# A change to a kernel

A Trainium2 kernel in raw Bass. Each change is traced through the code before it is run; then its result is given, and at the end why.

## The inputs

From the reference program:

~~~python
kernel_name = 'mk_early_fusion_embed_d1_tok_img256_r4_a2ace6'
~~~

The reference program's inputs, by name, type and shape:

~~~text
x: float32 [8, 64, 64, 64]
x_txt: int32 [8, 128]
L0_tok_Wq: float32 [64, 64]
L0_tok_bq: float32 [64]
L0_tok_Wk: float32 [64, 64]
L0_tok_bk: float32 [64]
L0_tok_Wv: float32 [64, 64]
L0_tok_bv: float32 [64]
L0_tok_Wo: float32 [64, 64]
L0_tok_bo: float32 [64]
L0_txt_shared_embedding: float32 [12504, 64]
L0_txt_hash_weights_table: float32 [25000, 2]
L0_attn_Wf: float32 [64, 512]
L0_attn_Uf: float32 [128, 512]
L0_attn_bf: float32 [512]
L0_attn_Wb: float32 [64, 512]
L0_attn_Ub: float32 [128, 512]
L0_attn_bb: float32 [512]
L0_attn_Wd: float32 [256, 512]
L0_attn_Ud: float32 [128, 512]
L0_attn_bd: float32 [512]
L0_attn_Wo: float32 [128, 64]
L0_attn_bo: float32 [64]
L0_ffn_attention_mask: float32 [8, 1, 1, 1024]
L0_ffn_wr: float32 [64, 1]
L0_ffn_br: float32 [1]
L0_ffn_w1: float32 [64, 256]
L0_ffn_b1: float32 [256]
L0_ffn_w2: float32 [256, 64]
L0_ffn_b2: float32 [64]
~~~

## The kernel

This version passes the check below. Parts that the changes do not touch are left out, as marked.

~~~python
from contextlib import ExitStack
import concourse.bass as bass
from concourse import mybir
F32 = mybir.dt.float32
F16 = mybir.dt.float16
BF16 = mybir.dt.bfloat16
I32 = mybir.dt.int32
ALU = mybir.AluOpType
ACT = mybir.ActivationFunctionType
AX = mybir.AxisListType
B, D, W = 8, 64, 64
GS, NH = 8, 8
T_IMG, T_TXT = (W // GS) ** 2, 128
# ... lines 14 to 16 left out
STRIPS = W // GS
SC = GS * B
TOK = T * B
CH_T = 16
CC = CH_T * B
CHUNKS = T // CH_T
TXT_CHUNKS = T_TXT // CH_T
IMG_CHUNKS = T_IMG // CH_T
HALF = T // 2
KEEP = max(1, int(0.5 * T)) - 1
EPS = 1e-5
# ... lines 28 to 32 left out
H_SCALE = 2.0 ** 15
U_SCALE = 2.0 ** 4
X_SCALE = 2.0 ** 12
W_SCALE = H_SCALE * U_SCALE / X_SCALE
SEED_SCALE = 2.0 ** 5
SEED_IDENT = H_SCALE * U_SCALE / SEED_SCALE
Z_ACT = 0.5 / (H_SCALE * U_SCALE)
NEG = -30000.0
ROOT_MAGIC = float(0x5f3759df)
GELU_C, GELU_S = 0.044715, 0.7978845608028654
PA = {}
_at = 0
for _name, _n in (("ident", 128), ("wq", 128), ("wk", 128), ("headmask", 16), ("bq", 1), ("res0", D), ("res1", D),
                  ("Uf", 512), ("Ub", 512), ("Wx2", 1024),
                  ("Ud", 512), ("Wd0", 512), ("Wd1", 512), ("bd", 4), ("Wo", D), ("w2a", 128), ("w2b", 128), ("b2", 1),
                  ("before", HALF)):
# ... lines 49 to 55 stand in the diff
    PB[_name] = (_at, _at + _n)
    _at += _n
PB_N = _at
# ... lines 59 to 63 left out
PC_N = _at
BUFS = 4
EARLY = 2
BLOCKS = PAIRS * 4
def build(nc, xg, xt, ids, table, hashw, packa, packb, packc, biasx, maskc, out):
    with ExitStack() as ctx:
        def sb(name, shape, dt=F32):
            return ctx.enter_context(nc.sbuf_tensor(name, shape, dt))
        def psum(name):
            return ctx.enter_context(nc.psum_tensor(name, [128, 512], F32))
        def sem(name):
            return ctx.enter_context(nc.semaphore(name))
        ca = sb("ca", [128, PA_N])
        cb = sb("cb", [65, PB_N])
        cc = sb("cc", [D, PC_N])
        bw = sb("bw", [128, 2 * 512])
        mk = sb("mk", [2, 640], F16)
        def A(name, rows=128):
            return ca[0:rows, PA[name][0]:PA[name][1]]
        def Bc(name, rows=D):
            return cb[0:rows, PB[name][0]:PB[name][1]]
        def Cc(name):
            return cc[:, PC[name][0]:PC[name][1]]
        X = sb("X", [128, BUFS, BLOCKS * 128])
# ... lines 88 to 91 left out
        qm = sb("qm", [128, 512])
        qk = sb("qk", [128, 512])
# ... lines 94 to 110 left out
        hidx = sb("hidx", [128, 2 * B], I32)
        widx = sb("widx", [128, B], I32)
        emb = sb("emb", [128, 2, TXT_CHUNKS, D])
        hwt = sb("hwt", [128, TXT_CHUNKS, 2])
        txt = sb("txt", [128, TXT_CHUNKS, D])
        sqT = sb("sqT", [D, T_IMG * B])
        spread = sb("spread", [128, T_IMG * B])
        xs = sb("xs", [128, T_IMG * B])
# ... lines 119 to 129 stand in the diff
        WC = sb("WC", [128, 2 * 512], F16)
        ident16 = sb("ident16", [128, 128], F16)
        Ua = sb("Ua", [128, 3 * 512], F16)
        Ul = sb("Ul", [128, 3 * 512], F16)
        Wda = sb("Wda", [128, 2 * 512], F16)
        Wdl = sb("Wdl", [128, 2 * 512], F16)
        G = [sb(f"G{d}", [128, 2, 5, B]) for d in range(2)]
# ... lines 137 to 139 left out
        ha = [sb(f"ha{d}", [128, B], F16) for d in range(2)]
        hb = [sb(f"hb{d}", [128, B], F16) for d in range(2)]
        zc = sb("zc", [128, 32])
        zcs = [sb(f"zcs{p}", [128, 32], F16) for p in range(2)]
        hist = sb("hist", [128, CC])
        sq = sb("sq", [D, CC])
        cen = sb("cen", [D, CC])
        var, var_nh, rstd, rt, ru, three_half = [sb(n, [128, 1]) for n in ("var", "var_nh", "rstd", "rt", "ru", "three_half")]
        xn = sb("xn", [65, CC])
        h2 = sb("h2", [D, CC])
# ... lines 150 to 161 left out
        ones16 = sb("ones16", [HALF, 2], BF16)
        keep = sb("keep", [128, CHUNKS])
        fin = sb("fin", [128, CHUNKS, D])
# ... lines 165 to 172 stand in the diff
            "zgfi zo gates ogate prod cell osc tanhc ha hfull hb".split())}
# ... lines 174 to 188 stand in the diff
            if count > 0:
                queue.wait_ge(semaphore, count)
# ... lines 191 to 196 left out
        def txt_cols(tile, rows, j):
            return tile[rows, T_IMG * B + j * 512:T_IMG * B + j * 512 + 512]
# ... lines 199 to 213 stand in the diff
        def own(i):
            return wrow[0:HALF, i * HALF * B:(i + 1) * HALF * B].rearrange("p (t b) -> p t b", b=B)
        def rival(j, n):
            return wcol[:, 8 * j:8 * j + 8].rearrange("p (o b) -> p o b", o=1).broadcast_to([HALF, n, B])
# ... lines 218 to 229 left out
        def _(sp):
            def pixels(n):
                after(sp, S["qsum"], n - BUFS + 1)
                after(sp, S["score_mm"], n - BUFS + 1)
                sp.dma_start(X[:, n % BUFS, :], xg[n]).then_inc(s_xg[n % BUFS], 16)
            def pixel_rows(n):
                after(sp, S["y_mm"], n - BUFS + 1)
                sp.dma_start(XT[:, n % BUFS, :], xt[n]).then_inc(s_xt[n % BUFS], 16)
            sp.dma_start(idx_i[:, :], ids).then_inc(s_ids, 16)
            sp.dma_start(ca[:, 0:PA_STRIP], packa[:, 0:PA_STRIP]).then_inc(s_ca, 16)
            pixels(0)
            sp.dma_start(mk[:, :], maskc).then_inc(s_mask, 16)
            sp.wait_ge(S["memset"], 1)
# ... lines 243 to 276 stand in the diff
                ins.then_inc(S["hash"], 1)
                pool.wait_ge(S["hash"], done[0])
            def rest(val, m):
                h_(pool.tensor_scalar(hq[:, :], val, 1.0 / m, None, ALU.mult))
                h_(pool.tensor_scalar(hm[:, :], hq[:, :], -float(m), None, ALU.mult))
                h_(pool.tensor_tensor(val, val, hm[:, :], ALU.add))
# ... lines 283 to 301 left out
            h_(pool.tensor_scalar(hp[:, :], hp[:, :], float(HASH_IC), None, ALU.add))
            for k in range(2):
                c = slice(k * B, k * B + B)
                h_(pool.tensor_tensor(hx[:, c], hp[:, c], idf[:, :], ALU.subtract))
                h_(pool.tensor_tensor(hx[:, c], hx[:, c], small[:, :], ALU.mult))
            h_(pool.tensor_tensor(hp[:, :], hp[:, :], hx[:, :], ALU.subtract))
# ... lines 308 to 357 stand in the diff
                    for m, (o, a, b, op) in enumerate(((rt, rstd, rstd, ALU.mult), (ru, rt, var_nh, ALU.mult),
                                                       (rt, ru, three_half, ALU.add), (rstd, rt, rstd, ALU.mult))):
                        if 4 * r + m > 0:
                            pool.wait_ge(S["newton"], k * 12 + (4 * r + m))
                        pool.tensor_tensor(o[:, :], a[:, :], b[:, :], op).then_inc(S["newton"], 1)
# ... lines 363 to 367 left out
        def _(pe):
            def mm(o, l, r, start=True, stop=True):
                return pe.matmul(o, l, r, start=start, stop=stop, skip_group_check=True)
# ... lines 371 to 404 left out
            def sums_out(n):
# ... lines 406 to 408 left out
                for j in range(4):
                    last = pe.transpose(p_x0[:, j * 128:j * 128 + 128], yrow[:, j * 128:j * 128 + 128], A("ident"))
                last.then_inc(S["yt_mm"], 1)
            def attn_out(n):
# ... lines 413 to 419 left out
                for q in range(4):
                    last = mm(zB[0:D, 0:64], M2[:, q * 64:q * 64 + 64], ysb[:, q * 64:q * 64 + 64], start=False)
                last.then_inc(S["o_mm"], 1)
            def value_out_weights():
                pe.wait_ge(s_cc, 16)
                for half in range(2):
                    mm(p_x1[half * D:half * D + D, 0:256], Cc("wv"), Cc("woh")[:, half * 256:half * 256 + 256], start=True)
                mm(p_x1[0:D, 256:257], Cc("wo"), Cc("bv"), start=False).then_inc(S["m2_mm"], 1)
            def centre(c0, c1, o):
# ... lines 429 to 457 stand in the diff
                    query_key(i + 2)
                if 0 <= i + 1 < STRIPS:
                    probs_out(i + 1)
                if 0 <= i + 2 < STRIPS:
# ... lines 462 to 467 stand in the diff
                    query(i + 3)
                if i == -1:
                    value_out_weights()
                if 0 <= i + 1 < STRIPS:
# ... lines 472 to 474 left out
                if i == 4:
                    pe.wait_ge(s_cb, 16)
                    pe.wait_ge(S["m2"], 1)
                    pe.wait_ge(S["btok"], 1)
# ... lines 479 to 501 stand in the diff
                return o_bank[d][:, 0:B] if g == 3 else z_bank[d][:, g * B:g * B + B]
            def seed(rows, t):
                pe.wait_ge(L["gates"][0], t + 1)
                for part in range(2):
                    mm(zA[:, 0:24], ident16[:, :], rows(part)[:, 0:24], start=(part == 0))
                pe.wait_ge(L["ogate"][0], t + 1)
# ... lines 508 to 519 left out
            def recur(d, net, t):
                def high(g):
                    for part in (Ua, Ul):
                        mm(z(g, d), U(part, net, g), ha[d][:, :], start=False)
                def low(g):
# ... lines 525 to 529 left out
                for g in range(3):
                    last = low(g)
                last.then_inc(L["zgfi"][d], 1)
                low(3).then_inc(L["zo"][d], 1)
            def enc_body(c, ahead, extra=None):
                for u in range(CH_T):
                    t = c * CH_T + u
# ... lines 537 to 546 stand in the diff
            pe.wait_ge(S["bias_lo"], 2)
            pe.wait_ge(S["ua"], 2)
            pe.wait_ge(S["ul"], 2)
            pe.wait_ge(S["h1"], STRIPS)
            pe.wait_ge(S["tt_copy"], 2)
# ... lines 552 to 558 stand in the diff
            enc_body(CHUNKS - 1, False)
# ... lines 560 to 567 stand in the diff
                for d in range(2):
                    c = slice(d * 512 + g * 128, d * 512 + g * 128 + 128)
                    for part, state in ((Wda, ha), (Wdl, ha), (Wda, hb)):
                        last = mm(p_t[:, 8 * g:8 * g + 8], part[:, c], state[d][:, :],
                                  start=(g == 0 and d == 0 and part is Wda and state is ha))
            last.then_inc(S["lat"], 1)
# ... lines 574 to 634 left out
        def _(act):
# ... lines 636 to 652 left out
            def sums(n):
# ... lines 654 to 656 left out
                for j in range(4):
                    last = act.activation(yrow[:, j * 128:j * 128 + 128], zA[:, j * 128:j * 128 + 128], ACT.Copy,
                                          scale=rsum[:, n % 2, j:j + 1])
                last.then_inc(S["yrow"], 1)
            def sums_up(n):
                act.wait_ge(S["yt_mm"], n + 1)
                after(act, S["o_mm"], n)
                for half in range(2):
                    last = act.copy(ysb[half * D:half * D + D, :].rearrange("c (q e n) -> c e q n", q=4, e=2)[:, 0, :, :],
                                    p_x0[UP, :].rearrange("c (n m) -> c m n", m=16)[:, 4 * half:4 * half + 4, :])
                last.then_inc(S["ys_up"], 1)
            def scaled(dst, src, n, scale, done):
                act.activation(g_block(dst, n), g_block(src, n), ACT.Copy, scale=2.0 * scale).then_inc(done, 1)
                act.activation(fio_blocks(dst, n), fio_blocks(src, n), ACT.Copy, scale=scale).then_inc(done, 1)
            def squares(q, c0, c1, o):
                act.wait_ge(S["cen"], q)
                act.activation(sqT[:, c0 * CC:c1 * CC], o[0:D, c0 * CC:c1 * CC], ACT.Square).then_inc(S["sq"], 1)
            def roots(q, c0, c1, o):
# ... lines 675 to 685 stand in the diff
            scaled(WC[DOWN, :], bw[DOWN, :], 2, W_SCALE, S["bias_hi"])
# ... lines 687 to 694 stand in the diff
                    probs(i + 1)
                if i == -1:
# ... lines 697 to 703 stand in the diff
                    exps(i + 2)
                if i == 4:
                    squares(1, 0, EARLY, p_cen)
# ... lines 707 to 728 stand in the diff
                act.activation(G[d][:, par, 1:4, :], z_bank[d][:, 0:3 * B].rearrange("p (g b) -> p g b", g=3), ACT.Tanh,
                               scale=Z_ACT).then_inc(L["gates"][d], 1)
                act.wait_ge(L["zo"][d], t + 1)
                act.activation(G[d][:, par, 4, :], o_bank[d][:, 0:B], ACT.Tanh, scale=Z_ACT).then_inc(L["ogate"][d], 1)
                act.wait_ge(L["cell"][d], t + 1)
                act.activation(tc[d], G[d][:, 1 - par, 0, :], ACT.Tanh, scale=0.5).then_inc(L["tanhc"][d], 1)
            def enc_body(c, extra=None):
# ... lines 736 to 744 stand in the diff
                if u == 1:
                    act.wait_ge(S["fcen"], k + 1)
                    act.activation(sq[:, :], p_small[0:D, 0:CC], ACT.Square).then_inc(S["fsq"], 1)
                    act.copy(cen[:, :], p_small[0:D, 0:CC]).then_inc(S["cenc"], 1)
                elif u == 7:
# ... lines 750 to 773 left out
        def _(v):
# ... lines 775 to 798 left out
            def sums_down(n):
                v.wait_ge(S["yt_mm"], n + 1)
                after(v, S["o_mm"], n)
                for half in range(2):
                    last = v.tensor_copy(
                        ysb[half * D:half * D + D, :].rearrange("c (q e n) -> c e q n", q=4, e=2)[:, 1, :, :],
                        p_x0[DOWN, :].rearrange("c (n m) -> c m n", m=16)[:, 8 + 4 * half:12 + 4 * half, :])
                last.then_inc(S["ys_down"], 1)
            def tokens(n):
                v.wait_ge(S["o_mm"], n + 1)
                for e in range(2):
                    last = v.tensor_scalar(
                        h1T[:, n * SC:n * SC + SC].rearrange("d (j g p e) -> d e j p g", j=4, g=2, e=2)[:, e, :, :, :],
# ... lines 812 to 867 stand in the diff
                                       ALU.subtract).then_inc(done, 1)
                v.scalar_tensor_tensor(fio_blocks(dst, n), fio_blocks(src, n), scale, fio_blocks(high, n), ALU.mult,
                                       ALU.subtract).then_inc(done, 1)
            v.wait_ge(s_ca, 16)
            v.tensor_scalar(bq64[:, :], A("bq"), float(GS * GS), None, ALU.mult).then_inc(S["consts"], 1)
            v.tensor_scalar(hms[:, :], A("headmask"), float(D // NH) ** -0.5 / (GS * GS), None, ALU.mult).then_inc(S["consts"], 1)
            v.wait_ge(S["consts"], 2)
# ... lines 875 to 882 stand in the diff
                    sums_down(i)
                if i + 3 < STRIPS:
# ... lines 885 to 888 left out
                elif i == -1:
                    v.wait_ge(S["m2_mm"], 1)
                    v.wait_ge(S["m2"], 1)
                    v.tensor_scalar(btok[:, :], p_x1[0:D, 256:257], Cc("bo"), None, ALU.add).then_inc(S["btok"], 1)
                if i == 0:
# ... lines 894 to 930 stand in the diff
                                       ALU.mult).then_inc(L["prod"][d], 1)
            def cell(d, t, par):
                v.wait_ge(L["prod"][d], t + 1)
                v.scalar_tensor_tensor(G[d][:, 1 - par, 0, :], prod[d][:, 0, :], 0.5, prod[d][:, 1, :], ALU.mult,
                                       ALU.add).then_inc(L["cell"][d], 1)
# ... lines 936 to 942 left out
                v.tensor_tensor(ha[d][:, :], osc[d][:, :], tc[d], ALU.mult).then_inc(L["ha"][d], 1)
# ... lines 944 to 946 left out
                v.tensor_tensor(hb[d][:, :], h_out, ha[d][:, :], ALU.subtract).then_inc(L["hb"][d], 1)
            def enc_body(c, ahead, extra=None):
                for u in range(CH_T):
                    t, par = c * CH_T + u, u % 2
                    state_high(0, t, H[0][:, :])
                    products(1, t, par)
                    state_low(0, t, H[0][:, :])
# ... lines 954 to 960 stand in the diff
                    state_low(1, t, H[1][:, :])
# ... lines 962 to 971 stand in the diff
            v.wait_ge(S["lat"], 1)
            v.scalar_tensor_tensor(zc[:, :].rearrange("p (g b) -> p g b", g=4), p_t[:, 0:32].rearrange("p (g b) -> p g b", g=4),
                                   SEED_SCALE / (H_SCALE * U_SCALE),
                                   A("bd").rearrange("p (g o) -> p g o", o=1).broadcast_to([128, 4, B]), ALU.mult,
                                   ALU.add).then_inc(S["zc"], 1)
# ... lines 977 to 980 left out
            v.tensor_copy(zcs[0][:, :], zc[:, :]).then_inc(S["zcs"], 1)
            v.wait_ge(S["zcs"], 1)
            v.tensor_tensor(zcs[1][:, :], zc[:, :], zcs[0][:, :], ALU.subtract).then_inc(S["zcs"], 1)
# ... lines 984 to 990 left out
                    v.tensor_scalar(var[:, :], p_a[:, 0:1], EPS, None, ALU.add).then_inc(S["varp"], 1)
# ... lines 992 to 1001 left out
                    v.tensor_tensor(xn[0:D, :], p_a[0:D, CC:2 * CC], cen[:, :], ALU.mult).then_inc(S["xn"], 1)
                elif u == 6:
                    v.wait_ge(S["xn"], k + 1)
                    v.tensor_tensor(parts[0:D, :], h2[:, :], xn[0:D, :], ALU.add).then_inc(S["at"], 1)
# ... lines 1006 to 1030 left out
                        v.tensor_copy(hist[:, 0:B], H[0][:, :]).then_inc(S["first_h"], 1)
# ... lines 1032 to 1161 left out
~~~

## The check

Each version is built for the chip and then run in the instruction-level simulator with its race detector on. The run must end, and the outputs must be finite and agree with the reference within bounds. A version can fail by a data race, a semaphore race, a deadlock, NaN or inf, wrong values, a read of memory that it has not written, or a refusal by the build. The simulator fills memory that was never written with NaN and refuses most reads of bytes that still belong to an earlier tile.

## Change 1, to the kernel above

~~~diff
--- before.py
+++ after.py
@@ -49,7 +49,7 @@
     PA[_name] = (_at, _at + _n)
     _at += _n
 PA_N = _at
-PA_STRIP, PA_ENC = PA["Uf"][0], PA["Ud"][0]
+PA_STRIP, PA_ENC, PA_DEC = PA["Uf"][0], PA["Ud"][0], PA["bd"][0]
 PB = {}
 _at = 0
 for _name, _n in (("center", 128), ("mean", 128), ("boA", 1), ("w1", 256), ("wr", 128)):
@@ -119,11 +119,10 @@
         vcol, vhalf, rcol, rtmp = [sb(n, [128, IMG_CHUNKS]) for n in ("vcol", "vhalf", "rcol", "rtmp")]
         txtn = sb("txtn", [128, TXT_CHUNKS, D])
         txt2 = sb("txt2", [128, TXT_CHUNKS, 2, D])
-        txt_hi = sb("txt_hi", [128, TXT_CHUNKS, D], F16)
         txt_sq = sb("txt_sq", [128, TXT_CHUNKS, D])
-        tmean, tscale = [sb(n, [128, TXT_CHUNKS]) for n in ("tmean", "tscale")]
-        tvar, tv_nh, troot, tr1, tr2, t_three = [sb(n, [128, TXT_CHUNKS + EARLY]) for n in (
-            "tvar", "tv_nh", "troot", "tr1", "tr2", "t_three")]
+        tmean, tssq = [sb(n, [128, TXT_CHUNKS]) for n in ("tmean", "tssq")]
+        tvar, tv_nh, troot, tr2 = [sb(n, [128, TXT_CHUNKS + EARLY]) for n in ("tvar", "tv_nh", "troot", "tr2")]
+        irt, iru, i_three = [sb(n, [128, IMG_CHUNKS - EARLY]) for n in ("irt", "iru", "i_three")]
         XK = sb("XK", [128, TOK], F16)
         XC = sb("XC", [128, TOK], F16)
         WK = sb("WK", [128, 2 * 512], F16)
@@ -165,8 +164,8 @@
         zA, zB, p_small, p_a, p_b, p_x0, p_x1, p_t = [psum(n) for n in (
             "zA", "zB", "p_small", "p_a", "p_b", "p_x0", "p_x1", "p_t")]
         p_x = [p_x0, p_x1]
-        s_ca, s_ce, s_cd, s_cb, s_cc, s_bias, s_mask, s_ids = [sem("s_" + n) for n in (
-            "ca", "ce", "cd", "cb", "cc", "bias", "mask", "ids")]
+        s_ca, s_ce, s_cd, s_cl, s_cb, s_cc, s_bias, s_mask, s_ids = [sem("s_" + n) for n in (
+            "ca", "ce", "cd", "cl", "cb", "cc", "bias", "mask", "ids")]
         s_xg = [sem(f"s_xg{i}") for i in range(BUFS)]
         s_xt = [sem(f"s_xt{i}") for i in range(BUFS)]
         L = {n: [sem(f"s_{n}{d}") for d in range(2)] for n in (
@@ -174,15 +173,13 @@
         S = {n: sem("s_" + n) for n in (
             "consts qsum q_mm qm k_mm qk score_mm negmax exp rsum pt_mm pt y_mm yrow yt_mm ys_up ys_down o_mm h1 "
             "m2_mm m2 btok ident16 wk wc ua ul bias_hi bias_lo "
-            "cen sq var root bc_mm xs xk_img x_img xk_txt x_txt hash hidx gath txt tt_mm tt_copy small_w memset "
-            "tsum tmean tcen tsq tvar tseed tnewton tscale txtn tn_mm spread first_h ud_hi ud_lo lat zc zcs "
-            "f_mm h2 fcen fsq cenc fvar varp vseed newton fbc xn "
+            "cen sq var root bc_mm xs xk_img x_img xk_txt x_txt hash hidx gath_late gath_early txt tt_mm tt_copy small_w memset "
+            "tmul tsum tmean tcen tsq tssq tvar tnewton txtn tn_mm spread first_h ud_hi ud_lo lat zc zcs "
+            "iseed inewton f_mm h2 fcen fsq cenc fvar varp vseed newton fbc xn "
             "r_mm wrow u_mm usq uin uin2 uth ug y2_mm bt at ab_mm ab wc_mm wcol equal beats pool_beats rank keep fin out"
         ).split()}
         block = ctx.enter_context(nc.Block())
-        WEIGHT_PIECES = 8
-        ROOTS = 13
-        NEWTON = 12
+        TEXT_NEWTON = 9
         STEADY = range(-3, STRIPS)
         UP, DOWN = slice(0, D), slice(D, 128)
         def after(queue, semaphore, count):
@@ -199,15 +196,10 @@
         tt_bank = (p_small, p_a)
         tn_bank = (p_t, p_b)
         p_cen = p_x1
-        def decoder_weights(k):
-            if k < 2:
-                c = ((0, 128), (128, 512))[k]
-                return (A("Ud")[:, c[0]:c[1]], Ua[:, 1024 + c[0]:1024 + c[1]], Ul[:, 1024 + c[0]:1024 + c[1]],
-                        U_SCALE * (2 - k))
-            m, c = (k - 2) // 3, ((0, 128), (128, 320), (320, 512))[(k - 2) % 3]
-            at = PA["Wd0"][0] + m * 512
-            return (ca[:, at + c[0]:at + c[1]], Wda[:, m * 512 + c[0]:m * 512 + c[1]],
-                    Wdl[:, m * 512 + c[0]:m * 512 + c[1]], U_SCALE * (2 if (k - 2) % 3 == 0 else 1))
+        LATE = range(EARLY, IMG_CHUNKS)
+        def decoder_weights(part):
+            return ((A("Ud"), Ua[:, 1024:1536], Ul[:, 1024:1536], 1),
+                    (ca[:, PA["Wd0"][0]:PA["Wd1"][1]], Wda[:, :], Wdl[:, :], 2))[part]
         tc = [p_x[d][:, B:2 * B] for d in range(2)]
         z_bank = (zA, p_a)
         o_bank = (zB, p_small)
@@ -243,34 +235,24 @@
             for row in (D, D + 32):
                 sp.dma_start(bw[row:row + 1, :], biasx).then_inc(s_bias, 16)
             pixels(1)
+            sp.dma_start(ca[:, PA_STRIP:PA_ENC], packa[:, PA_STRIP:PA_ENC]).then_inc(s_ce, 16)
             sp.dma_start(cc[:, :], packc).then_inc(s_cc, 16)
             pixel_rows(0)
+            pixels(2)
+            sp.dma_start(ca[:, PA_ENC:PA_DEC], packa[:, PA_ENC:PA_DEC]).then_inc(s_cd, 16)
             sp.dma_start(cb[:, :], packb).then_inc(s_cb, 16)
-            for n in range(2, STRIPS):
+            pixel_rows(1)
+            for n in range(3, STRIPS):
                 pixels(n)
                 pixel_rows(n - 1)
-                if n == STRIPS - 1:
-                    sp.dma_start(ca[:, PA_STRIP:PA_ENC], packa[:, PA_STRIP:PA_ENC]).then_inc(s_ce, 16)
             pixel_rows(STRIPS - 1)
-            sp.dma_start(ca[:, PA_ENC:PA_N], packa[:, PA_ENC:PA_N]).then_inc(s_cd, 16)
+            sp.dma_start(ca[:, PA_DEC:PA_N], packa[:, PA_DEC:PA_N]).then_inc(s_cl, 16)
             store(sp, 0)
             store(sp, 2)
             sp.wait_ge(S["out"], 16 * CHUNKS // STORE_CHUNKS)
         @block.gpsimd
         def _(pool):
             pool.memset(bw[:, :], 0.0).then_inc(S["memset"], 1)
-            for d in range(2):
-                pool.memset(G[d][:, :, 0:4, :], 0.0).then_inc(L["gates"][d], 1)
-                pool.memset(G[d][:, :, 4, :], 0.0).then_inc(L["ogate"][d], 1)
-                pool.memset(ha[d][:, :], 0.0).then_inc(L["ha"][d], 1)
-                pool.memset(hb[d][:, :], 0.0).then_inc(L["hb"][d], 1)
-            pool.memset(three_half[:, :], 1.5).then_inc(S["memset"], 1)
-            pool.memset(t_three[:, :], 1.5).then_inc(S["memset"], 1)
-            pool.memset(ones16[:, :], 1.0).then_inc(S["memset"], 1)
-            pool.wait_ge(S["memset"], 4)
-            pool.memset(xn[64:65, :], 1.0).then_inc(S["memset"], 1)
-            pool.memset(XC[DOWN, :], X_SCALE).then_inc(S["memset"], 1)
-            pool.wait_ge(S["memset"], 6)
             done = [0]
             def h_(ins):
                 done[0] += 1
@@ -308,50 +290,63 @@
             pool.tensor_copy(hidx[:, :], hp[:, :]).then_inc(S["hidx"], 1)
             pool.tensor_scalar(widx[:, :], idf[:, :], float(VOCAB - 1), None, ALU.min).then_inc(S["hidx"], 1)
             pool.wait_ge(S["hidx"], 2)
-            for k in range(TXT_CHUNKS):
+            for k in reversed(range(TXT_CHUNKS)):
+                landed = S["gath_late"] if k >= TXT_CHUNKS // 2 else S["gath_early"]
                 for h in range(2):
                     pool.indirect_dma_start(
                         out=emb[:, h, k, :], out_offset=None, in_=table,
                         in_offset=bass.IndirectOffsetOnAxis(ap=hidx[:, h * B + k:h * B + k + 1], axis=0)
-                    ).then_inc(S["gath"], 16)
+                    ).then_inc(landed, 16)
                 pool.indirect_dma_start(
                     out=hwt[:, k, :], out_offset=None, in_=hashw,
                     in_offset=bass.IndirectOffsetOnAxis(ap=widx[:, k:k + 1], axis=0)
-                ).then_inc(S["gath"], 16)
-            pool.wait_ge(S["gath"], 3 * TXT_CHUNKS * 16)
-            for h in range(2):
-                pool.tensor_tensor(emb[:, h, :, :], emb[:, h, :, :],
-                                   hwt[:, :, h:h + 1].broadcast_to([128, TXT_CHUNKS, D]), ALU.mult).then_inc(S["txt"], 1)
-            pool.wait_ge(S["txt"], 2)
-            pool.tensor_tensor(txt[:, :, :], emb[:, 0, :, :], emb[:, 1, :, :], ALU.add).then_inc(S["txt"], 1)
-            def each(ap):
-                return ap[:, 0:TXT_CHUNKS].rearrange("p (b o) -> p b o", o=1).broadcast_to([128, TXT_CHUNKS, D])
-            pool.wait_ge(S["tsum"], 1)
-            pool.tensor_scalar(tmean[:, :], tmean[:, :], 1.0 / D, None, ALU.mult).then_inc(S["tmean"], 1)
-            pool.wait_ge(S["tmean"], 1)
-            pool.tensor_tensor(txtn[:, :, :], txt[:, :, :], each(tmean), ALU.subtract).then_inc(S["tcen"], 1)
-            pool.wait_ge(S["tcen"], 1)
-            pool.tensor_tensor(txt_sq[:, :, :], txtn[:, :, :], txtn[:, :, :], ALU.mult).then_inc(S["tsq"], 1)
-            pool.wait_ge(S["tseed"], 1)
-            for r in range(3):
-                for m, (o, a, b, op) in enumerate(((tr1, troot, troot, ALU.mult), (tr2, tr1, tv_nh, ALU.mult),
-                                                   (tr1, tr2, t_three, ALU.add), (troot, tr1, troot, ALU.mult))):
-                    pool.tensor_tensor(o[:, :], a[:, :], b[:, :], op).then_inc(S["tnewton"], 1)
-                    pool.wait_ge(S["tnewton"], 4 * r + m + 1)
-            pool.tensor_scalar(tscale[:, :], troot[:, 0:TXT_CHUNKS], X_SCALE, None, ALU.mult).then_inc(S["tscale"], 1)
-            pool.wait_ge(S["tscale"], 1)
-            pool.tensor_tensor(txt2[:, :, 1, :], txtn[:, :, :], each(tscale), ALU.mult).then_inc(S["txtn"], 1)
-            pool.wait_ge(S["txtn"], 1)
-            pool.tensor_copy(txt_hi[:, :, :], txt2[:, :, 1, :]).then_inc(S["txtn"], 1)
-            pool.wait_ge(S["txtn"], 2)
-            pool.tensor_copy(txt2[:, :, 0, :], txt_hi[:, :, :]).then_inc(S["txtn"], 1)
-            pool.tensor_tensor(txt2[:, :, 1, :], txt2[:, :, 1, :], txt_hi[:, :, :], ALU.subtract).then_inc(S["txtn"], 1)
-            pool.wait_ge(s_cd, 16)
+                ).then_inc(landed, 16)
+            half = TXT_CHUNKS // 2
+            def text_centred(n, j):
+                c = slice(j * half, j * half + half)
+                def each(ap):
+                    return ap[:, c].rearrange("p (b o) -> p b o", o=1).broadcast_to([128, half, D])
+                for h in range(2):
+                    pool.tensor_tensor(emb[:, h, c, :], emb[:, h, c, :],
+                                       hwt[:, c, h:h + 1].broadcast_to([128, half, D]), ALU.mult).then_inc(S["tmul"], 1)
+                pool.wait_ge(S["tmul"], 2 * n + 2)
+                pool.tensor_tensor(txt[:, c, :], emb[:, 0, c, :], emb[:, 1, c, :], ALU.add).then_inc(S["txt"], 1)
+                pool.wait_ge(S["tsum"], n + 1)
+                pool.tensor_scalar(tmean[:, c], tmean[:, c], 1.0 / D, None, ALU.mult).then_inc(S["tmean"], 1)
+                pool.wait_ge(S["tmean"], n + 1)
+                pool.tensor_tensor(txtn[:, c, :], txt[:, c, :], each(tmean), ALU.subtract).then_inc(S["tcen"], 1)
+                pool.wait_ge(S["tcen"], n + 1)
+                pool.tensor_tensor(txt_sq[:, c, :], txtn[:, c, :], txtn[:, c, :], ALU.mult).then_inc(S["tsq"], 1)
+            pool.wait_ge(S["gath_late"], 3 * half * 16)
+            text_centred(0, 1)
+            for d in range(2):
+                pool.memset(G[d][:, :, 0:4, :], 0.0).then_inc(L["gates"][d], 1)
+                pool.memset(G[d][:, :, 4, :], 0.0).then_inc(L["ogate"][d], 1)
+                pool.memset(ha[d][:, :], 0.0).then_inc(L["ha"][d], 1)
+                pool.memset(hb[d][:, :], 0.0).then_inc(L["hb"][d], 1)
+            pool.memset(three_half[:, :], 1.5).then_inc(S["memset"], 1)
+            pool.memset(i_three[:, :], 1.5).then_inc(S["memset"], 1)
+            pool.memset(ones16[:, :], 1.0).then_inc(S["memset"], 1)
+            pool.memset(xn[:, :], 1.0).then_inc(S["memset"], 1)
+            pool.memset(XC[:, :], X_SCALE).then_inc(S["memset"], 1)
+            pool.wait_ge(S["gath_early"], 3 * half * 16)
+            text_centred(1, 0)
+            pool.wait_ge(s_cl, 16)
             pool.tensor_scalar(A("bd")[:, 1:4], A("bd")[:, 1:4], SEED_SCALE, None, ALU.mult).then_inc(S["small_w"], 1)
             pool.tensor_scalar(A("bd")[:, 0:1], A("bd")[:, 0:1], 2.0 * SEED_SCALE, None, ALU.mult).then_inc(S["small_w"], 1)
             pool.tensor_scalar(A("Wo"), A("Wo"), 1.0 / H_SCALE, None, ALU.mult).then_inc(S["small_w"], 1)
             for w in ("w2a", "w2b"):
                 pool.tensor_scalar(A(w), A(w), 0.5, None, ALU.mult).then_inc(S["small_w"], 1)
+            late = rcol[:, EARLY:IMG_CHUNKS]
+            pool.wait_ge(S["memset"], 6)
+            pool.wait_ge(S["iseed"], 3)
+            for r in range(3):
+                for m, (o, a, b, op) in enumerate(((irt[:, :], late, late, ALU.mult),
+                                                   (iru[:, :], irt[:, :], vhalf[:, EARLY:IMG_CHUNKS], ALU.mult),
+                                                   (irt[:, :], iru[:, :], i_three[:, :], ALU.add),
+                                                   (late, irt[:, :], late, ALU.mult))):
+                    pool.tensor_tensor(o, a, b, op).then_inc(S["inewton"], 1)
+                    pool.wait_ge(S["inewton"], 4 * r + m + 1)
             def newton(k):
                 pool.wait_ge(S["vseed"], k + 1)
                 for r in range(3):
@@ -429,29 +424,28 @@
                 mm(o[:, c0 * CC:c1 * CC], Bc("center"), h1T[:, c0 * CC:c1 * CC]).then_inc(S["cen"], 1)
             def variances(c0, c1, o):
                 for k in range(c0, c1):
-                    last = mm(o[:, k:k + 1], sqT[:, k * CC:k * CC + CC], Bc("mean")[:, 0:1], start=(k == c0))
+                    last = mm(o[:, k:k + 1], sqT[:, k * CC:k * CC + CC], Bc("mean")[:, 0:1])
                 last.then_inc(S["var"], 1)
             def spread_roots(c0, c1, col, o):
                 for k in range(c0, c1):
-                    last = mm(o[:, k * CC:k * CC + CC], col[:, k - c0:k - c0 + 1].broadcast_to([128, 128]), A("ident"),
-                              start=(k == c0))
+                    last = mm(o[:, k * CC:k * CC + CC], col[:, k - c0:k - c0 + 1].broadcast_to([128, 128]), A("ident"))
                 last.then_inc(S["bc_mm"], 1)
-            def text_raw():
-                pe.wait_ge(S["txt"], 3)
-                pe.wait_ge(S["qm"], STRIPS)
-                pe.wait_ge(S["qk"], STRIPS)
-                for k in range(TXT_CHUNKS):
-                    last = pe.transpose(tt_bank[k // 4][0:D, (k % 4) * 128:(k % 4) * 128 + 128], txt[:, k, :], A("ident"))
+            def text_raw(n, j):
+                pe.wait_ge(S["txt"], n + 1)
+                if n == 0:
+                    pe.wait_ge(S["qk"], STRIPS)
+                else:
+                    pe.wait_ge(S["qm"], STRIPS)
+                for k in range(4 * j, 4 * j + 4):
+                    last = pe.transpose(tt_bank[j][0:D, (k % 4) * 128:(k % 4) * 128 + 128], txt[:, k, :], A("ident"))
                 last.then_inc(S["tt_mm"], 1)
-            def text_normal():
-                pe.wait_ge(S["txtn"], 4)
-                pe.wait_ge(S["exp"], STRIPS)
-                pe.wait_ge(S["pt"], STRIPS)
-                for j in (1, 0):
-                    for k in range(4 * j, 4 * j + 4):
-                        last = pe.transpose(tn_bank[j][:, (k % 4) * 128:(k % 4) * 128 + 128],
-                                            txt2[:, k, :, :].rearrange("p i d -> p (i d)"), A("ident"))
-                    last.then_inc(S["tn_mm"], 1)
+            def text_normal(n, j):
+                pe.wait_ge(S["txtn"], n + 1)
+                pe.wait_ge(S["exp"] if j == 1 else S["pt"], STRIPS)
+                for k in range(4 * j, 4 * j + 4):
+                    last = pe.transpose(tn_bank[j][:, (k % 4) * 128:(k % 4) * 128 + 128],
+                                        txt2[:, k, :, :].rearrange("p i d -> p (i d)"), A("ident"))
+                last.then_inc(S["tn_mm"], 1)
             pe.wait_ge(s_ca, 16)
             for i in STEADY:
                 if 0 <= i + 2 < STRIPS:
@@ -462,6 +456,9 @@
                     if i + 2 == 0:
                         pe.wait_ge(s_mask, 16)
                     scores(i + 2)
+                if i == 5:
+                    pe.wait_ge(S["sq"], 1)
+                    variances(0, EARLY, p_cen[:, 256:258])
                 if 0 <= i < STRIPS:
                     sums_out(i)
                 if i + 3 < STRIPS:
@@ -479,23 +476,24 @@
                     pe.wait_ge(S["h1"], 2 * EARLY)
                     centre(0, EARLY, p_cen)
                 elif i == 5:
-                    pe.wait_ge(S["sq"], 1)
-                    variances(0, EARLY, p_cen[:, 256:258])
-                    text_raw()
+                    text_raw(0, 1)
                 elif i == 6:
-                    pe.wait_ge(S["tnewton"], NEWTON)
+                    text_raw(1, 0)
+                    pe.wait_ge(S["tnewton"], TEXT_NEWTON)
                     spread_roots(0, EARLY, troot[:, TXT_CHUNKS:TXT_CHUNKS + EARLY], p_cen[:, 256:512])
-                    text_normal()
-            def last_chunk(u):
-                if u == 3:
-                    pe.wait_ge(S["h1"], STRIPS)
-                    centre(EARLY, IMG_CHUNKS, p_b)
-                elif u == 5:
-                    pe.wait_ge(S["sq"], 2)
-                    variances(EARLY, IMG_CHUNKS, p_t)
-                elif u == 13:
-                    pe.wait_ge(S["root"], ROOTS)
-                    spread_roots(EARLY, IMG_CHUNKS, rcol[:, EARLY:IMG_CHUNKS], p_t)
+                    text_normal(0, 1)
+            text_normal(1, 0)
+            def beside(hs):
+                for c in LATE:
+                    if hs == 4 + 2 * (c - EARLY):
+                        pe.wait_ge(S["h1"], STRIPS)
+                        centre(c, c + 1, p_b)
+                    elif hs == 12 + 2 * (c - EARLY):
+                        pe.wait_ge(S["sq"], 1 + IMG_CHUNKS - EARLY)
+                        variances(c, c + 1, p_t)
+                    elif hs == 22 + 2 * (c - EARLY):
+                        pe.wait_ge(S["inewton"], 12)
+                        spread_roots(c, c + 1, rcol[:, c:c + 1], p_t)
             def U(part, net, g):
                 return part[:, net * 512 + g * 128:net * 512 + g * 128 + 128]
             def z(g, d):
@@ -537,10 +535,12 @@
                     recur(0, 0, t)
                     inputs(1, t)
                     if extra is not None:
-                        extra(u)
+                        extra(2 * u)
                     recur(1, 1, t)
                     if ahead or u < CH_T - 1:
                         inputs(0, c * CH_T + (u + 1))
+                    if extra is not None:
+                        extra(2 * u + 1)
             pe.wait_ge(S["memset"], 6)
             pe.wait_ge(S["wk"], 2)
             pe.wait_ge(S["wc"], 2)
@@ -552,7 +552,7 @@
             pe.wait_ge(S["x_img"], 1)
             inputs(0, 0)
             pe.wait_ge(S["x_txt"], 2)
-            enc_body(0, True, last_chunk)
+            enc_body(0, True, beside)
             pe.wait_ge(S["x_img"], 2)
             with pe.Fori(1, CHUNKS - 1) as c:
                 enc_body(c, True)
@@ -560,8 +560,8 @@
             for d in range(2):
                 pe.wait_ge(L["ha"][d], T + 1)
                 pe.wait_ge(L["hb"][d], T + 1)
-            pe.wait_ge(S["ud_hi"], WEIGHT_PIECES)
-            pe.wait_ge(S["ud_lo"], WEIGHT_PIECES)
+            pe.wait_ge(S["ud_hi"], 4)
+            pe.wait_ge(S["ud_lo"], 4)
             pe.wait_ge(S["small_w"], 5)
             pe.wait_ge(S["ident16"], 1)
             for g in range(4):
@@ -675,11 +675,11 @@
                 act.wait_ge(S["bc_mm"], q)
                 act.copy(spread[:, c0 * CC:c1 * CC], o[:, c0 * CC:c1 * CC]).then_inc(S["spread"], 1)
             def image_high(q, c0, c1):
-                act.wait_ge(S["xs"], q)
+                act.wait_ge(S["xs"], 1 if q == 1 else IMG_CHUNKS - EARLY + 1)
                 act.copy(XK[:, c0 * CC:c1 * CC], xs[:, c0 * CC:c1 * CC]).then_inc(S["xk_img"], 1)
             def text_high(j):
                 act.wait_ge(S["tn_mm"], 2 - j)
-                act.copy(txt_cols(XK, slice(0, 128), j), tn_bank[j][:, :]).then_inc(S["xk_txt"], 1)
+                act.activation(txt_cols(XK, slice(0, 128), j), tn_bank[j][:, :], ACT.Copy, scale=X_SCALE).then_inc(S["xk_txt"], 1)
             act.wait_ge(s_ca, 16)
             act.activation(ident16[:, :], A("ident"), ACT.Copy, scale=SEED_IDENT).then_inc(S["ident16"], 1)
             act.wait_ge(s_bias, 32)
@@ -687,8 +687,9 @@
             for i in STEADY:
                 if 0 <= i + 2 < STRIPS:
                     query_key(i + 2)
-                if i == 7:
-                    roots(1, 0, EARLY, p_cen[:, 256:512])
+                if i == -2:
+                    act.wait_ge(s_ce, 16)
+                    scaled(WK[:, :], A("Wx2"), 2, W_SCALE, S["wk"])
                 if 0 <= i < STRIPS:
                     sums(i)
                 if 0 <= i + 1 < STRIPS:
@@ -697,7 +698,8 @@
                     act.wait_ge(S["m2_mm"], 1)
                     act.copy(M2[:, :], p_x1[:, 0:256]).then_inc(S["m2"], 1)
                 if i == 7:
-                    scaled(Ua[:, 0:1024], ca[:, PA["Uf"][0]:PA["Ub"][1]], 2, U_SCALE, S["ua"])
+                    roots(1, 0, EARLY, p_cen[:, 256:512])
+                    text_high(1)
                 if 0 <= i < STRIPS:
                     sums_up(i)
                 if 0 <= i + 2 < STRIPS:
@@ -707,22 +709,22 @@
                 elif i == 6:
                     act.wait_ge(S["tt_mm"], 1)
                     act.copy(txt_cols(h1T, UP, 1), tt_bank[1][0:D, :]).then_inc(S["tt_copy"], 1)
-                    act.wait_ge(s_ce, 16)
-                    scaled(WK[:, :], A("Wx2"), 2, W_SCALE, S["wk"])
-            text_high(1)
+                elif i == -2:
+                    scaled(Ua[:, 0:1024], ca[:, PA["Uf"][0]:PA["Ub"][1]], 2, U_SCALE, S["ua"])
+                elif i == -1:
+                    act.wait_ge(s_cd, 16)
+                    for part in range(2):
+                        src, high, _, n = decoder_weights(part)
+                        scaled(high, src, n, U_SCALE, S["ud_hi"])
             image_high(1, 0, EARLY)
             text_high(0)
-            def last_chunk(u):
-                if u == 3:
-                    squares(2, EARLY, IMG_CHUNKS, p_b)
-                elif 4 <= u < 4 + WEIGHT_PIECES:
-                    if u == 4:
-                        act.wait_ge(s_cd, 16)
-                    src, dst, _, scale = decoder_weights(u - 4)
-                    act.activation(dst, src, ACT.Copy, scale=scale).then_inc(S["ud_hi"], 1)
-                elif u == 13:
-                    roots(2, EARLY, IMG_CHUNKS, p_t)
-                elif u == 14:
+            def beside(hs):
+                for c in LATE:
+                    if hs == 8 + 2 * (c - EARLY):
+                        squares(1 + IMG_CHUNKS - EARLY, c, c + 1, p_b)
+                    elif hs == 26 + c - EARLY:
+                        roots(1 + IMG_CHUNKS - EARLY, c, c + 1, p_t)
+                if hs == 29:
                     image_high(2, EARLY, IMG_CHUNKS)
             def step(d, t, par):
                 act.wait_ge(L["zgfi"][d], t + 1)
@@ -736,9 +738,9 @@
                 for u in range(CH_T):
                     for d in range(2):
                         step(d, c * CH_T + u, u % 2)
-                    if extra is not None:
-                        extra(u)
-            enc_body(0, last_chunk)
+                        if extra is not None:
+                            extra(2 * u + d)
+            enc_body(0, beside)
             with act.Fori(1, CHUNKS) as c:
                 enc_body(c)
             def mlp(u, k):
@@ -812,56 +814,73 @@
                         zB[0:D, 32 * e:32 * e + 32].rearrange("d (j p g) -> d j p g", j=4, g=2),
                         btok[:, :], None, ALU.add)
                 last.then_inc(S["h1"], 1)
-            def text_variances():
+            def text_means(n, j):
+                c = slice(4 * j, 4 * j + 4)
+                v.wait_ge(S["txt"], n + 1)
+                v.tensor_reduce(tmean[:, c], txt[:, c, :], AX.X, ALU.add).then_inc(S["tsum"], 1)
+            def text_squares(n, j):
+                c = slice(4 * j, 4 * j + 4)
+                v.wait_ge(S["tsq"], n + 1)
+                v.tensor_reduce(tssq[:, c], txt_sq[:, c, :], AX.X, ALU.add).then_inc(S["tssq"], 1)
+            def text_roots():
                 v.wait_ge(S["var"], 1)
                 v.tensor_scalar(tvar[:, TXT_CHUNKS:], p_cen[:, 256:256 + EARLY], EPS, None, ALU.add).then_inc(S["tvar"], 1)
-                v.wait_ge(S["tsq"], 1)
-                v.tensor_reduce(tmean[:, :], txt_sq[:, :, :], AX.X, ALU.add).then_inc(S["tvar"], 1)
+                v.wait_ge(S["tssq"], 2)
+                v.tensor_scalar(tvar[:, 0:TXT_CHUNKS], tssq[:, :], 1.0 / D, EPS, ALU.mult, ALU.add).then_inc(S["tvar"], 1)
                 v.wait_ge(S["tvar"], 2)
-                v.tensor_scalar(tvar[:, 0:TXT_CHUNKS], tmean[:, :], 1.0 / D, EPS, ALU.mult, ALU.add).then_inc(S["tvar"], 1)
-                v.wait_ge(S["tvar"], 3)
                 v.tensor_scalar(tr2[:, :].bitcast(I32), tvar[:, :].bitcast(I32), 1, None,
                                 ALU.logical_shift_right).then_inc(S["tvar"], 1)
                 v.tensor_scalar(tv_nh[:, :], tvar[:, :], -0.5, None, ALU.mult).then_inc(S["tvar"], 1)
+                v.wait_ge(S["tvar"], 3)
+                v.tensor_scalar(troot[:, :].bitcast(I32), tr2[:, :].bitcast(I32), -1.0, ROOT_MAGIC, ALU.mult,
+                                ALU.add).then_inc(S["tvar"], 1)
                 v.wait_ge(S["tvar"], 5)
-                v.tensor_scalar(troot[:, :].bitcast(I32), tr2[:, :].bitcast(I32), -1.0, ROOT_MAGIC, ALU.mult,
-                                ALU.add).then_inc(S["tseed"], 1)
-            rd = [0]
-            def r_(ins):
-                rd[0] += 1
-                ins.then_inc(S["root"], 1)
-            def root():
-                v.wait_ge(S["root"], rd[0])
-            def root_guess(q, c0, c1, o):
-                c = slice(c0, c1)
-                v.wait_ge(S["var"], q)
-                r_(v.tensor_scalar(vcol[:, c], o[:, c], EPS, None, ALU.add))
-                r_(v.tensor_scalar(vhalf[:, c], o[:, c], EPS, -0.5, ALU.add, ALU.mult))
-                root()
-                r_(v.tensor_scalar(rtmp[:, c].bitcast(I32), vcol[:, c].bitcast(I32), 1, None, ALU.logical_shift_right))
-                root()
-                r_(v.tensor_scalar(rcol[:, c].bitcast(I32), rtmp[:, c].bitcast(I32), -1.0, ROOT_MAGIC, ALU.mult, ALU.add))
-                root()
-            def root_better(c0, c1):
-                c = slice(c0, c1)
-                r_(v.tensor_tensor(rtmp[:, c], rcol[:, c], rcol[:, c], ALU.mult))
-                root()
-                r_(v.tensor_tensor(rtmp[:, c], rtmp[:, c], vhalf[:, c], ALU.mult))
-                root()
-                r_(v.scalar_tensor_tensor(rcol[:, c], rtmp[:, c], 1.5, rcol[:, c], ALU.add, ALU.mult))
-                root()
+                for r in range(3):
+                    v.tensor_tensor(tr2[:, :], troot[:, :], troot[:, :], ALU.mult).then_inc(S["tnewton"], 1)
+                    v.wait_ge(S["tnewton"], 3 * r + 1)
+                    v.tensor_tensor(tr2[:, :], tr2[:, :], tv_nh[:, :], ALU.mult).then_inc(S["tnewton"], 1)
+                    v.wait_ge(S["tnewton"], 3 * r + 2)
+                    v.scalar_tensor_tensor(troot[:, :], tr2[:, :], 1.5, troot[:, :], ALU.add, ALU.mult).then_inc(S["tnewton"], 1)
+                    v.wait_ge(S["tnewton"], 3 * r + 3)
+            def text_scaled(j):
+                half = TXT_CHUNKS // 2
+                for i in range(2):
+                    last = v.tensor_tensor(
+                        txt2[:, j * half:j * half + half, i, :], txtn[:, j * half:j * half + half, :],
+                        troot[:, j * half:j * half + half].rearrange("p (b o) -> p b o", o=1).broadcast_to([128, half, D]),
+                        ALU.mult)
+                last.then_inc(S["txtn"], 1)
+            late = slice(EARLY, IMG_CHUNKS)
+            def late_root(m):
+                if m == 0:
+                    v.wait_ge(S["var"], IMG_CHUNKS - EARLY + 1)
+                    v.tensor_scalar(vcol[:, late], p_t[:, late], EPS, None, ALU.add).then_inc(S["iseed"], 1)
+                elif m == 1:
+                    v.tensor_scalar(vhalf[:, late], p_t[:, late], EPS, -0.5, ALU.add, ALU.mult)
+                elif m == 2:
+                    v.wait_ge(S["iseed"], 1)
+                    v.tensor_scalar(rtmp[:, late].bitcast(I32), vcol[:, late].bitcast(I32), 1, None,
+                                    ALU.logical_shift_right).then_inc(S["iseed"], 1)
+                elif m == 3:
+                    v.wait_ge(S["iseed"], 2)
+                    v.tensor_scalar(rcol[:, late].bitcast(I32), rtmp[:, late].bitcast(I32), -1.0, ROOT_MAGIC, ALU.mult,
+                                    ALU.add).then_inc(S["iseed"], 1)
             def normalised(q, c0, c1, o):
                 c = slice(c0 * CC, c1 * CC)
                 v.wait_ge(S["spread"], q)
                 v.scalar_tensor_tensor(xs[:, c], o[:, c], X_SCALE, spread[:, c], ALU.mult, ALU.mult).then_inc(S["xs"], 1)
             def image_low(q, c0, c1):
                 c = slice(c0 * CC, c1 * CC)
-                v.wait_ge(S["xs"], q)
+                v.wait_ge(S["xs"], 1 if q == 1 else IMG_CHUNKS - EARLY + 1)
+                v.wait_ge(S["memset"], 6)
                 v.tensor_copy(XC[UP, c], xs[UP, c])
                 v.wait_ge(S["xk_img"], q)
                 v.tensor_tensor(XK[DOWN, c], xs[DOWN, c], XK[DOWN, c], ALU.subtract).then_inc(S["x_img"], 1)
-            def text_copy(j):
-                v.wait_ge(S["xk_txt"], 2 - j)
+            def text_copy(n, j):
+                v.wait_ge(S["xk_txt"], n + 1)
+                v.scalar_tensor_tensor(txt_cols(XK, DOWN, j), tn_bank[j][DOWN, :], X_SCALE, txt_cols(XK, DOWN, j), ALU.mult,
+                                       ALU.subtract)
+                v.wait_ge(S["memset"], 6)
                 v.tensor_copy(txt_cols(XC, UP, j), txt_cols(XK, UP, j)).then_inc(S["x_txt"], 1)
             def lows(dst, src, high, n, scale, done):
                 v.scalar_tensor_tensor(g_block(dst, n), g_block(src, n), 2.0 * scale, g_block(high, n), ALU.mult,
@@ -875,8 +894,22 @@
             for i in STEADY:
                 if 0 <= i + 1 < STRIPS:
                     recips(i + 1)
+                if i == 5:
+                    text_squares(1, 0)
+                    text_roots()
                 if i + 3 < STRIPS:
                     group_sums(i + 3)
+                if i == -2:
+                    v.wait_ge(S["wk"], 2)
+                    lows(WC[UP, :], A("Wx2", D), WK[UP, :], 2, W_SCALE, S["wc"])
+                elif i == -1:
+                    v.wait_ge(S["ua"], 2)
+                    lows(Ul[:, 0:1024], ca[:, PA["Uf"][0]:PA["Ub"][1]], Ua[:, 0:1024], 2, U_SCALE, S["ul"])
+                elif i == 0:
+                    v.wait_ge(S["ud_hi"], 4)
+                    for part in range(2):
+                        src, high, low, n = decoder_weights(part)
+                        lows(low, src, high, n, U_SCALE, S["ud_lo"])
                 if 0 <= i + 2 < STRIPS:
                     maxima(i + 2)
                 if 0 <= i < STRIPS:
@@ -894,37 +927,29 @@
                     v.wait_ge(S["btok"], 1)
                 if 0 <= i < STRIPS:
                     tokens(i)
-                if i == 4:
-                    v.wait_ge(S["txt"], 3)
-                    v.tensor_reduce(tmean[:, :], txt[:, :, :], AX.X, ALU.add).then_inc(S["tsum"], 1)
+                if i == 3:
+                    text_means(0, 1)
+                elif i == 4:
+                    text_squares(0, 1)
+                    text_means(1, 0)
                 elif i == 5:
-                    text_variances()
-                    v.wait_ge(S["tt_mm"], 1)
+                    text_scaled(1)
+                elif i == 6:
+                    text_scaled(0)
+                    normalised(1, 0, EARLY, p_cen)
+                    v.wait_ge(S["tt_mm"], 2)
                     v.tensor_copy(txt_cols(h1T, UP, 0), tt_bank[0][0:D, :]).then_inc(S["tt_copy"], 1)
-                elif i == 6:
-                    v.wait_ge(S["wk"], 2)
-                    lows(WC[UP, :], A("Wx2", D), WK[UP, :], 2, W_SCALE, S["wc"])
-            v.wait_ge(S["ua"], 2)
-            lows(Ul[:, 0:1024], ca[:, PA["Uf"][0]:PA["Ub"][1]], Ua[:, 0:1024], 2, U_SCALE, S["ul"])
-            normalised(1, 0, EARLY, p_cen)
+                    text_copy(0, 1)
             image_low(1, 0, EARLY)
-            text_copy(1)
-            text_copy(0)
-            def last_chunk(u):
-                if u == 5:
-                    root_guess(2, EARLY, IMG_CHUNKS, p_t)
-                elif u in (6, 7, 8):
-                    root_better(EARLY, IMG_CHUNKS)
-                elif u == 14:
-                    normalised(2, EARLY, IMG_CHUNKS, p_b)
-                elif u == 15:
+            text_copy(1, 0)
+            def beside(hs):
+                for c in LATE:
+                    if hs == 27 + c - EARLY:
+                        normalised(c, c, c + 1, p_b)
+                if 15 <= hs < 19:
+                    late_root(hs - 15)
+                elif hs == 31:
                     image_low(2, EARLY, IMG_CHUNKS)
-                if u == 8:
-                    assert rd[0] == ROOTS
-                if 6 <= u < 6 + WEIGHT_PIECES:
-                    src, high, dst, scale = decoder_weights(u - 6)
-                    v.wait_ge(S["ud_hi"], u - 5)
-                    v.scalar_tensor_tensor(dst, src, scale, high, ALU.mult, ALU.subtract).then_inc(S["ud_lo"], 1)
             def products(d, t, par):
                 v.wait_ge(L["gates"][d], t + 2)
                 v.scalar_tensor_tensor(prod[d][:, :, :], G[d][:, par, 2:4, :], 1.0, G[d][:, par, 0:2, :], ALU.add,
@@ -954,7 +979,7 @@
                     cell(1, t, par)
                     scaled_o(1, t, par)
                     if extra is not None:
-                        extra(u)
+                        extra(2 * u)
                     state_high(1, t, H[1][:, :])
                     if ahead or u < CH_T - 1:
                         products(0, c * CH_T + (u + 1), 1 - par)
@@ -962,10 +987,12 @@
                     if ahead or u < CH_T - 1:
                         cell(0, c * CH_T + (u + 1), 1 - par)
                         scaled_o(0, c * CH_T + (u + 1), 1 - par)
+                    if extra is not None:
+                        extra(2 * u + 1)
             products(0, 0, 0)
             cell(0, 0, 0)
             scaled_o(0, 0, 0)
-            enc_body(0, True, last_chunk)
+            enc_body(0, True, beside)
             with v.Fori(1, CHUNKS - 1) as c:
                 enc_body(c, True)
             enc_body(CHUNKS - 1, False)
~~~

### Trace

1. Hunks in order.
- PA_DEC is added.
- `txt_hi` and `tscale` go; `tssq`, `irt`, `iru`, `i_three` come.
- Semaphore `s_cl` and several S names are added; `gath` is split.
- Decoder weights go from eight pieces to two parts.
- sp reorders the `ca` pieces into ce, cd, cl.
- Pool's memsets move behind the first text half and now cover all of `xn` and `XC`. Text runs in two halves, and Pool does the late image Newton.
- PE splits `text_raw` and `text_normal`, drops `start=(k == c0)`, and issues late image work per half step (`beside`).
- ACT scales by X_SCALE in `text_high` and prepares weights early.
- Vector takes the text roots and scaling, `late_root` and `text_copy`.

2. Loads. ce covers Uf up to Ud, cd covers Ud, Wd0, Wd1, and cl covers bd onward. ACT waits `s_ce` before WK and Ua, and `s_cd` before Ud and Wd. Vector reads these columns only after `wk` 2, `ua` 2 or `ud_hi` 4, which ACT raises afterwards. Pool's in-place scaling of bd, Wo, w2a, w2b waits `s_cl`. Scales match the old pieces: 2x on the first 128 columns, 1x on the rest, provided the unprinted `g_block` takes those columns. `ud_hi` is 2 parts x 2 = 4, as is `ud_lo`, and PE waits 4 and 4.

3. Memset count: bw 1, three_half 2, i_three 3, ones16 4, xn 5, XC 6. sp's wait for 1 needs only bw. Could the full `XC` memset overwrite Vector's upper half? `image_low` and `text_copy` both wait `memset` 6 before their `XC` writes. Vector's `xn[0:D]` write comes later on the same queue, and PE waits 6 too. Newton on Pool follows Pool's own wait for 6.

4. G, ha and hb are zeroed later. PE's `inputs` waits `gates` t+1 = 1 and `ogate` 1. ACT writes G after `zgfi`, and Vector needs `gates` t+2 = 2, so the memset precedes both writers.

5. Gathers: four chunks x three DMAs x 16 = 192 on each semaphore, and each wait asks for the full 192. The Trainium skill's DMA page says only the full count proves landing, and it is met here. No gather of the other half shares the count.

6. Text halves on Pool. n=0, j=1: `tmul` 2, `txt` 1, `tsum` 1, `tmean` 1, `tcen` 1, `tsq` 1. n=1 gives 4, 2, 2, 2, 2, 2. Every cross-instruction read on Pool has a wait. The slices 4:8 and 0:4 are disjoint, and `tssq` reaches 2 before `text_roots` reads it.

7. Vector roots. `tvar`: 1 image, 2 text, wait 2, shift 3, half 4, wait 3, seed 5, wait 5. Then three trips of three operations give `tnewton` 9 = TEXT_NEWTON, each dependent read waited. `text_scaled` reads `txtn` after `tsq` 2, hence after `tcen` 2.

8. Does Vector at i=5 block PE? `text_roots` needs `var` 1. PE issues it in i=5 after scores(7), on `sq` 1 from the end of ACT's i=4. Vector's strip 7 masking stands at i=4, and `recips(6)` stands before the text roots. The bodies of scores and query are left out. Nothing printed makes PE's earlier part need Vector's maxima(7).

9. Does Vector at i=6 block? `normalised(1)` needs `spread` 1, from ACT at i=7 after sums(7). That needs rsum from recips(7), already issued by Vector at i=6, and PE's i=6 value product. PE's attn_out(6) needs `sums_down(6)`, earlier in the same Vector trip. PE then waits `txt` 2, `tnewton` 9 and `txtn` 1, all raised by then. `text_copy(0, 1)` needs `xk_txt` 1, from ACT at i=7 after `tn_mm` 1. No cycle.

10. Banks for text. text_raw(0,1) writes p_a at i=5, after scores(7). text_raw(1,0) writes p_small at i=6. text_normal(0,1) writes p_b at i=6 after `exp` 8, and text_normal(1,0) writes p_t after `pt` 8. The strip bank assignment is left out. PE's order places the last strip's consumers ahead of these writes on the likely assignment. Encoder writes to p_a and p_small wait `tt_copy` 2; reuse of p_b and p_t waits `x_txt` 2, raised after both readers.

11. `start=True` on every variance and spread matmul: the Trainium skill's PSUM page says it clears bits over the bank, not data. Each output is one complete matmul, so nothing is lost.

12. Late image, IMG_CHUNKS=4, EARLY=2, c=2,3. PE centre at hs 4, 6 gives `cen` 2, 3. ACT squares at 8, 10 both wait 3, giving `sq` 2, 3. PE variances at 12, 14 wait 3, giving `var` 3. Vector seeds at 15..18. PE spreads at 22, 24 wait `inewton` 12, giving `bc_mm` 3. ACT copies at 26, 27 wait 3, so PE is out of p_t, giving `spread` 2, 3. Vector normalises at 27, 28 on 2 and 3, giving `xs` 3. ACT image_high at 29, Vector image_low at 31.

13. `late_root(1)` writes `vhalf` without an increment. Does Pool read it early? m=2 and m=3 follow on Vector, whose queue is strict FIFO by the Trainium skill's PSUM page, and m=3 raises `iseed` to 3 after further waits. Pool waits 3. This closes, and its p_t read also precedes PE's spread.

14. Cycles at hs 27 to 29: ACT hs 29 waits `xs` 3 from Vector's hs 28, placed after `scaled_o(1,14)`. ACT's step(1,14) precedes hs 29 and from Vector directly needs only cell(1,14), issued earlier. Vector hs 28 needs ACT hs 27. No loop. Forward token 32 starts long after `x_img` 2.

15. Values: ACT writes fp16(x*4096) into both XK halves. Vector turns DOWN into the remainder and copies UP to XC. `vhalf` is negative, so +1.5 is right on Pool.

16. No fault found. The riskiest access is the full `XC` memset against Vector's upper-half writes, closed by `v.wait_ge(S["memset"], 6)`. Residual risk lies in the unprinted bank assignment. The forecast is a pass.

Verdict before the run: it passes the check (chance of passing: 80 in 100).

### Result

The version deadlocked.

~~~text
DeadlockException: Deadlock detected!
simulate(): machine quiescent with 16 timeline(s) still parked — deadlock:
  core 0 I-1735: parked on SemWait { wait: SyncWait { sync_type: semaphore, id: 175, ant_name: Some("s_x_img"), wait_mode: sem_ge_imm, wait_value: Some(2), wait_reg: None }, receive_overhead_ns: 12 }
  core 0 I-318: parked on SemWait { wait: SyncWait { sync_type: semaphore, id: 213, ant_name: Some("s_vseed"), wait_mode: sem_ge_reg, wait_value: None, wait_reg: Some("Pool_tmp_315") }, receive_overhead_ns: 35 }
  core 0 I-5203: parked on SemWait { wait: SyncWait { sync_type: semaphore, id: 117, ant_name: Some("s_zgfi0"), wait_mode: sem_ge_reg, wait_value: None, wait_reg: Some("Activation_tmp_5200") }, receive_overhead_ns: 8 }
  core 0 I-6321: parked on SemWait { wait: SyncWait { sync_type: semaphore, id: 121, ant_name: Some("s_gates0"), wait_mode: sem_ge_imm, wait_value: Some(18), wait_reg: None }, receive_overhead_ns: 7 }
[cut]
~~~

## Trying a fix

The printed part of the message, which is cut, has PE at `x_img` 2, ACT at `zgfi0` and Vector at `gates0` 18. `products(d, t, par)` waits t + 2, so 18 is `products(0, 16, ...)`, issued by Vector in `enc_body(0, True, beside)` at u = 15. That gate needs ACT's step(0, 16), which needs PE's `recur(0, 0, 16)`, the first in the loop behind `pe.wait_ge(S["x_img"], 2)`. Vector raises `x_img` to 2 only in `image_low(2, ...)`, which `elif hs == 31:` puts at `extra(2 * u + 1)`, after those products: a cycle. A repair must issue `image_low` before Vector's look-ahead into token 16. The call `extra(30)` does, and keeps PE's wait guarding its reads. The other odd half steps, 15, 17 and 27, look ahead only inside chunk 0.

~~~diff
--- before.py
+++ after.py
@@ -949,5 +949,5 @@
                 if 15 <= hs < 19:
                     late_root(hs - 15)
-                elif hs == 31:
+                elif hs == 30:
                     image_low(2, EARLY, IMG_CHUNKS)
             def products(d, t, par):
~~~

At half step 30 Vector has issued only work up to token 15, whose gates PE produces before its `x_img` wait. `xs` 3 comes from Vector's own half step 28 and `xk_img` 2 from ACT's 29, after step(1, 14), so neither wait closes a new cycle. Counts and columns stay the same. The remaining risk is a second fault in the later chunks, the decoder or left-out readers of the `cl` piece, which the deadlock would have hidden. Chance of passing: 88 in 100.

The patched version passed the check.

The pass confirms that moving `image_low` one half step breaks the cycle; the patched version was not run on a chip. It cures the fault. "A repair must issue `image_low` before Vector's look-ahead" is too strict: `x_img` 1 already covers the columns of chunks 0 and 1, so PE's wait for `x_img` 2 could instead move to just before the inputs of token 32, provided the left-out body of `inputs` reads no late image column sooner. That repair was not run. The gates that the try ascribes to PE are written by ACT, from sums that PE makes before its wait.

## Why change 1 failed

The rule comes from the code: in-order queues with a circular wait never move. Before the change, `image_low` ran at u == 15 through `extra(u)`, which stood ahead of Vector's look-ahead products; that order protected these lines. A chip would hang as well, since these semaphore waits can never be met.

The trace in hindsight. Step 14 went wrong. It tested hs 27 to 29, wrote "No loop", and dismissed the remainder with "Forward token 32 starts long after `x_img` 2". With CH_T = 16, PE's wait stands before the recurrence of token 16, not 32. Step 16 then repeated the miss: it found no fault and placed the residual risk in the bank assignment. Step 12 had noted "Vector image_low at 31" without locating extra(31) among its Vector neighbours.

The diff showed the trap. In Vector's `enc_body` the place of the old `extra(u)` is now the place of `extra(2 * u)`. The new `extra(2 * u + 1)` stands after products, cell and scaled_o of the next token, which for u = 15 belongs to the next chunk.

Step 13 was not the fault. `late_root(2)`, `late_root(3)` and other Vector work follow the `vhalf` write before `iseed` reaches 3, and the patched version keeps that write without an increment.

To carry over. When side work is moved to a new hook in a software-pipelined loop body, place each hook among its queue neighbours. Check that no wait before it on that queue needs, directly or through other engines, an engine that is itself waiting for that side work.
